# A change to a kernel

A Trainium2 kernel in raw Bass. Each change is traced through the code before it is run; then its result is given, and at the end why.

## The inputs

The reference program's inputs, by name, type and shape:

~~~text
x: float32 [64, 64, 256]
ctx_1024: float32 [64, 256, 256]
mask_Bx1x1xS2_bk0: bool [64, 1, 1, 256]
L0_xattn_Wq: float32 [256, 256]
L0_xattn_Wk: float32 [256, 256]
L0_xattn_Wv: float32 [256, 256]
L0_xattn_Wo: float32 [256, 256]
L0_xattn_rel_bias: float32 [16, 32]
L0_attn_norm_g: float32 [256]
L0_attn_norm_b: float32 [256]
L0_attn_Wq: float32 [256, 1024]
L0_attn_Wkv: float32 [256, 2048]
L0_attn_q_scale: float32 [64]
L0_attn_k_scale: float32 [64]
L0_attn_null_kv: float32 [16, 4, 64]
L0_attn_Wout: float32 [1024, 256]
L0_ffn_wi: float32 [1024, 256]
L0_ffn_bi: float32 [1024]
L0_ffn_wo: float32 [256, 1024]
L0_ffn_bo: float32 [256]
L0_ffn_lora_A: float32 [8, 16, 256]
L0_ffn_lora_B: float32 [8, 1024, 16]
L0_ffn_gate_w: float32 [8, 256]
L0_ffn_gate_b: float32 [8]
~~~

## The kernel

This version passes the check below. Parts that the changes do not touch are left out, as marked.

~~~python
from contextlib import ExitStack
import numpy as np
import concourse.bass as bass
from concourse import mybir
F32, F16 = mybir.dt.float32, mybir.dt.float16
I32, U8 = mybir.dt.int32, mybir.dt.uint8
ALU = mybir.AluOpType
ACT = mybir.ActivationFunctionType
AX = mybir.AxisListType.X
P = 128
B, TQ, TK, D = 64, 64, 256, 256
BU = P // TQ
UNITS = B // BU
KD = D // P
XH, XD = 16, D // 16
XPAIRS = XH // 2
XTILES = BU * XPAIRS
NBUCKET, DIAGS = 32, TQ + TK
AH, AD, NNULL = 16, 64, 2
# ... lines 20 to 31 left out
TURN_LAG = 3
PV_LAG = 2
QUAD = 4
S_BUFS, PT_BUFS = TURN_LAG + 1, 2 * QUAD
SLOTS = range(-14, 2 * (XTILES + TURN_LAG + PV_LAG))
SLOT = dict(
# ... lines 38 to 47 left out
    dve_x_residual=(-12,), dve_x_split_turned=(-14,), dve_a_residual=(-9,), dve_x_split_k=(-14, -14),
    dve_x_spread_q=(-13,), dve_f_stats=(-7,), dve_a_stats=(-11, -10), dve_f_norm=(-6,), dve_a_norm=(-11, -8),
    dve_f_split_turned=(-3,), dve_a_split_turned=(-8, 0), dve_a_lengths=(2, 4), dve_a_unit=(8, 10),
# ... lines 51 to 57 stand in the diff
PER_UNIT = dict(
    x_loaded=16, ctx_loaded=16, mask_loaded=16, out_stored=16,
# ... lines 60 to 67 stand in the diff
    aq_turned=2, aq_spread=2, ak_turned=2, ak_placed=2, as_done=4, as_biased=4, a_soft=10,
    a_exp=2, ap_turned=4, ap_copied=4, apv_done=2, apv_hi=2, apv_copied=2, ao_done=1, x2_ready=1,
    f_kept=1, f_stats=2, f_rstd=2, f_normed=1, f_turned=1, f_turned_copied=2, z_done=1,
# ... lines 71 to 73 left out
ONCE = ("consts", "rel_loaded", "first_consts", "table_stored", "table_loaded", "set_pe", "set_act", "set_dve", "set_pool",
        "half", "staged0", "staged1", "split_hi", "split_lo")
def constants():
    r = np.arange(DIAGS) - (TQ - 1)
    far = 8 + sum((np.abs(r) >= t).astype(np.int64) for t in (12, 16, 23, 32, 46, 64, 91))
    bucket = (r > 0) * 16 + np.where(np.abs(r) < 8, np.abs(r), far)
    onehot = (bucket[None, :] == np.arange(NBUCKET)[:, None]).astype(np.float32)
    start = 2.0 ** (-2.0 ** (-(np.log2(AH) - 3)))
    slopes = np.array([start * start ** i for i in range(AH)], dtype=np.float32)
    q = np.arange(TQ)[:, None]
    col = np.concatenate([NNULL + np.arange(TQ), np.arange(NNULL)])[None, :]
    dist = -np.abs(col - (q + NNULL)).astype(np.float32)
    alibi = slopes[None, :, None] * dist[:, None, :]
# ... lines 87 to 100 stand in the diff
            return ctx.enter_context(nc.sbuf_tensor(name, shape, dt))
        def bank(name):
            return ctx.enter_context(nc.psum_tensor(name, [P, 512], F32))
        sem = {n: ctx.enter_context(nc.semaphore(n)) for n in (*PER_UNIT, *ONCE)}
        def at(name, u, k):
            return u * PER_UNIT[name] + k
        def seen(u):
            return not isinstance(u, int) or u >= 0
# ... lines 109 to 119 left out
        f_wi, f_wo = split("f_wi", [P, KD, FF]), split("f_wo", [P, FC, D])
        f_loraB, f_zw = split("f_loraB", [P, FF]), split("f_zw", [P, KD, P + E])
        f_bi, f_bis = sb("f_bi", [BIAS_ROWS, 2 * P]), sb("f_bis", [BIAS_ROWS, 2 * P], F16)
# ... lines 123 to 129 stand in the diff
        reltab = sb("reltab", [XH, DIAGS])
        bias = sb("bias", [P, XPAIRS, TK])
        nulls = sb("nulls", [AH * NNULL, AD])
        null_sq = sb("null_sq", [AH * NNULL, AD])
        null_len, half = sb("null_len", [AH * NNULL, 2]), sb("half", [P, 2 * AH])
        x_ld, x_res, x_n = sb("x_ld", [P, D]), sb("x_res", [P, D]), sb("x_n", [P, D])
        ctxT, mask32, negm = sb("ctxT", [P, KD, BU, TK]), sb("mask32", [32, BU * TK // 4], I32), sb("negm", [32, BU * TK], F16)
        x_st, x_mv, x_rs = sb("x_st", [P, 6]), sb("x_mv", [P, 2]), sb("x_rs", [P, 2])
        ctxS, xnT = split("ctxS", [P, KD, BU * TK]), split("xnT", [P, KD, P])
        qT, kT = split("qT", [P, KD, BU, 2, TQ]), sb("kT", [P, KD, 2, BU, TK], F16)
        v = sb("v", [P, BU * 2, D])
# ... lines 141 to 149 stand in the diff
        a_st, a_mv, a_rs = sb("a_st", [P, 2, 6]), sb("a_mv", [P, 2, 2]), sb("a_rs", [P, 2, 2])
        aT = split("aT", [P, KD, P])
        a_nT, anT = sb("a_nT", [P, KD, P]), split("anT", [P, KD, P])
# ... lines 153 to 159 left out
        akT = sb("akT", [P, APAIRS, BU, AK])
        av = sb("av", [AK, BU, INNER])
# ... lines 162 to 175 left out
        ps_s = [bank("ps_s0"), bank("ps_s1")]
        ps_t = [bank("ps_t0"), bank("ps_t1")]
        ps_o = bank("ps_o")
# ... lines 179 to 187 left out
        def due(name, s):
            return [n for n, slot in enumerate(SLOT[name]) if slot == s]
# ... lines 190 to 210 left out
        def _(sp):
            def load(u):
                if seen(u - 1):
                    sp.wait_ge(sem["x_normed"], lone(sp, "x_normed", u - 1, 1))
                if seen(u - 1):
                    sp.wait_ge(sem["x_kept"], lone(sp, "x_kept", u - 1, 1))
                sp.dma_start(x_ld[:], io["x"][bass.ts(u, P), :]).then_inc(sem["x_loaded"], 16)
                if seen(u - 1):
                    sp.wait_ge(sem["mask_scaled"], lone(sp, "mask_scaled", u - 1, 1))
                sp.dma_start(mask32[:], io["mask"][bass.ts(u, 1), :].broadcast_to([32, BU * TK // 4])).then_inc(sem["mask_loaded"], 16)
            def load_ctx(u):
                if seen(u - 1):
                    sp.wait_ge(sem["ctx_split"], lone(sp, "ctx_split", u - 1, 2))
                if seen(u - 1):
                    sp.wait_ge(sem["v_done"], lone(sp, "v_done", u - 1, 2))
                sp.dma_start(ctxT[:].rearrange("p c b k -> p (c b k)"),
                             io["ctxT"][bass.ts(u, P), :]).then_inc(sem["ctx_loaded"], 16)
            def stack_mask(u):
                sp.wait_ge(sem["mask_scaled"], lone(sp, "mask_scaled", u, 1))
                if seen(u - 1):
                    sp.wait_ge(sem["scores_done"], lone(sp, "scores_done", u - 1, XTILES))
                sp.dma_start(kst[MASK_ROW:P].rearrange("p n b k -> p n (b k)"),
                             negm[:].unsqueeze(1).broadcast_to([32, XPAIRS, BU * TK])).then_inc(sem["mask_stacked"], 16)
            def get(to, hbm, first, name):
                rows = to.shape[0]
# ... lines 236 to 238 left out
            def stack_k_out(u):
                if seen(u - 1):
                    sp.wait_ge(sem["k_stacked"], lone(sp, "k_stacked", u - 1, 32))
                sp.wait_ge(sem["k_copied"], lone(sp, "k_copied", u, 2))
                sp.dma_start(k_hbm.ap().rearrange("g k p n -> p (g k) n"),
                             kT[:].rearrange("p g k b n -> p (g k) (b n)")).then_inc(sem["k_out"], 16)
            def stack_q_out(u):
                if seen(u - 1):
                    sp.wait_ge(sem["q_stacked"], lone(sp, "q_stacked", u - 1, 32))
                for k, done in enumerate(("q_hi", "q_spread")):
                    sp.wait_ge(sem[done], lone(sp, done, u, 1))
                    sp.dma_start(q_hbm.ap()[:, k].rearrange("g p n -> p g n"),
                                 qT[:, k].rearrange("p g b h q -> p g (b h q)")).then_inc(sem["q_out"], 16)
            def stack_k_in(u):
                if seen(u - 1):
                    sp.wait_ge(sem["scores_done"], lone(sp, "scores_done", u - 1, XTILES))
                sp.wait_ge(sem["k_out"], lone(sp, "k_out", u, 16))
                get(kst[0:32], k_hbm, 0, "k_stacked")
                get(kst[32:96], k_hbm, 0, "k_stacked")
            def stack_q_in(u):
                if seen(u - 1):
                    sp.wait_ge(sem["scores_done"], lone(sp, "scores_done", u - 1, XTILES))
                sp.wait_ge(sem["q_out"], lone(sp, "q_out", u, 32))
                get(qst[0:64], q_hbm, 0, "q_stacked")
                get(qst[64:96], q_hbm, 0, "q_stacked")
            def const(dst, src):
                sp.dma_start(dst, src).then_inc(sem["consts"], 16)
                const.n += 1
            const.n = 0
            def piece(n):
                if n >= 2:
                    sp.wait_ge(sem["split_lo"], n - 1)
                name, first, cols, _ = pieces[n]
                src = io[name][:, first:first + cols].rearrange("(c p) n -> p c n", p=P)
                to = staged(n)[0].rearrange("p (c n) -> p c n", n=cols)
                sp.dma_start(to, src).then_inc(sem["staged1" if n % 2 else "staged0"], 16)
            sp.dma_start(relT[:], io["relT"]).then_inc(sem["rel_loaded"], 16)
            sp.dma_start(onehot[:], io["c_onehot"]).then_inc(sem["rel_loaded"], 16)
            load(0)
            load_ctx(0)
# ... lines 279 to 285 stand in the diff
            for n in range(2, X_PIECES):
                piece(n)
            sp.wait_ge(sem["table_stored"], 16)
            for h2 in range(2):
                src = bass.AP(table_ap.tensor, h2 * TQ * DIAGS + TQ - 1,
                              [[DIAGS - 1, TQ], [2 * TQ * DIAGS, XPAIRS], [1, TK]])
                sp.dma_start(bias[h2 * TQ:(h2 + 1) * TQ, :, :], src).then_inc(sem["table_loaded"], 16)
            const(nulls[:], io["null_k"])
            const(av[TQ:AK, 0, :], io["null_v"])
            const(av[TQ:AK, 1, :], io["null_v"])
            sp.wait_ge(sem["half"], 2)
            const(f_bi[0:4, :], io["f_bi"])
            const(f_bi[32:BIAS_ROWS, :], io["f_bi"])
            const(f_chunk[:], io["c_chunk"])
            const(f_bo2[:], io["f_bo"].partition_broadcast(P))
            const(f_gb[:], io["f_gb"].partition_broadcast(P))
            const(lower[:], io["c_lower"])
            const(a_g[:], io["a_g"])
            const(a_b[:], io["a_b"])
            for h2 in range(2):
                const(a_qs[h2 * AD:(h2 + 1) * AD, :], io["a_qs"])
                const(a_ks[h2 * AD:(h2 + 1) * AD, :], io["a_ks"])
            const(alibi[:], io["c_alibi"])
            assert const.n == N_CONST
            def step(i, do_x, do_a, do_f):
                if do_x:
# ... lines 312 to 323 left out
                if do_f:
                    u = i - 2
                    sp.wait_ge(sem["out_ready"], lone(sp, "out_ready", u, 1))
                    sp.dma_start(out[bass.ts(u, P), :], f_out[:]).then_inc(sem["out_stored"], 16)
            steps(sp, step)
            sp.wait_ge(sem["out_stored"], 16 * UNITS)
        ALL_CONST = 16 * N_CONST
        @block.tensor
        def _(pe):
            mm, turn = nc.tensor.matmul, nc.tensor.transpose
            def mm3(to, left, right, start, stop, **flags):
                mm(to, left(0), right(0), start=start, stop=False, **flags)
                mm(to, left(0), right(1), start=False, stop=False, **flags)
                return mm(to, left(1), right(0), start=False, stop=stop, **flags)
            def setup_table():
                pe.wait_ge(sem["rel_loaded"], 32)
                mm(ps_s[0][0:XH, 0:DIAGS], relT[:], onehot[:], start=True, stop=True)\
                    .then_inc(sem["set_pe"], 1)
                pe.wait_ge(sem["set_dve"], 1)
            def setup_nulls():
                pe.wait_ge(sem["consts"], ALL_CONST)
                pe.wait_ge(sem["set_pool"], 3)
                turn(ps_a[0][0:AD, 0:AH * NNULL], nulls[:], ident[0:32, 0:32])\
                    .then_inc(sem["set_pe"], 1)
                pe.wait_ge(sem["set_act"], 1)
            def x_k(u, g):
                if isinstance(u, int) and u == 0:
# ... lines 351 to 358 stand in the diff
                last.then_inc(sem["k_done"], 1)
            def x_v(u, n):
                if isinstance(u, int) and u == 0:
                    pe.wait_ge(sem["split_lo"], 2)
                if seen(u - 1):
                    pe.wait_ge(sem["probs_copied"], at("probs_copied", u - 1, XTILES - 1 + n))
# ... lines 365 to 371 left out
            def x_turn(u):
# ... lines 373 to 375 left out
                for c in range(KD):
                    last = turn(ps_f[:, c * P:(c + 1) * P], x_n[:, c * P:(c + 1) * P], ident[:])
# ... lines 378 to 388 left out
            def x_scores(u, t):
# ... lines 390 to 395 left out
                elif t >= 2:
                    pe.wait_ge(sem["biased"], at("biased", u, t - 1))
# ... lines 398 to 404 stand in the diff
                    pe.wait_ge(sem["probs_copied"], at("probs_copied", u, t - 1))
                for c in range(2):
                    last = turn(ps_t[t % 2][:, c * P:(c + 1) * P], S[:, t % S_BUFS, c * P:(c + 1) * P], ident[:])
                last.then_inc(sem["probs_turned"], 1)
            def x_pv(u, n):
                b, g = n // KD, n % KD
                pe.wait_ge(sem["probs_copied"], at("probs_copied", u, QUAD * (n + 1)))
# ... lines 412 to 415 left out
                o = ps_o[:, (g * BU + b) * P:(g * BU + b + 1) * P]
                for c in range(2):
                    for p4 in range(QUAD):
                        pair = QUAD * g + p4
# ... lines 420 to 425 stand in the diff
                    last = mm3(ps_o[:, 0:D], lambda k: oT[:, k, g].rearrange("p b q -> p (b q)"),
                               lambda k: wo[:, k, g, :], g == 0, g == KD - 1)
                last.then_inc(sem["xo_done"], 1)
            def a_turn(u, n):
# ... lines 430 to 436 left out
                for c in range(KD):
                    last = turn(ps_a[0][:, (n * KD + c) * P:(n * KD + c + 1) * P],
                                src[:, c * P:(c + 1) * P], ident[:])
# ... lines 440 to 563 left out
            pe.wait_ge(sem["first_consts"], 32)
            pe.wait_ge(sem["half"], 4)
            def step(i, do_x, do_a, do_f):
# ... lines 567 to 571 left out
                for s in SLOTS:
# ... lines 573 to 614 left out
                    if do_f:
                        for n in due("pe_f_first", s):
                            f_first(uf, n)
                        for n in due("pe_f_second", s):
                            f_second(uf, n)
# ... lines 620 to 625 stand in the diff
                        if s % 2 == 1 and 0 <= t - TURN_LAG < XTILES:
                            x_turn_probs(i, t - TURN_LAG)
                        if s % 2 == 1 and 0 <= t - TURN_LAG - PV_LAG and (t - TURN_LAG - PV_LAG) % QUAD == QUAD - 1:
                            x_pv(i, (t - TURN_LAG - PV_LAG) // QUAD)
            steps(pe, step)
        @block.scalar
        def _(act):
            go = nc.scalar.activation
            def setup_nulls():
# ... lines 635 to 637 left out
                for h2 in range(2):
                    for b in range(BU):
                        last = go(akT[h2 * AD:(h2 + 1) * AD, :, b, TQ:AK], src[:, h2], ACT.Copy)
                last.then_inc(sem["set_act"], 1)
            def split_hi(n):
                act.wait_ge(sem["staged1" if n % 2 else "staged0"], 16 * (n // 2 + 1))
                src, hi, _ = staged(n)
                go(hi, src, ACT.Copy, scale=UP).then_inc(sem["split_hi"], 1)
            def x_split_ctx(u):
# ... lines 647 to 649 left out
                go(ctxS[:, 0].rearrange("p c n -> p (c n)"), ctxT[:].rearrange("p c b k -> p (c b k)"),
                   ACT.Copy).then_inc(sem["ctx_split"], 1)
            def x_copy_turned(u):
                act.wait_ge(sem["x_turned"], at("x_turned", u, 1))
                go(xnT[:, 0].rearrange("p c t -> p (c t)"), ps_f[:, 0:2 * P], ACT.Copy)\
                    .then_inc(sem["x_turned_copied"], 1)
            def x_copy_k(u, g):
# ... lines 657 to 660 left out
                go(kT[:, g, 0].rearrange("p b k -> p (b k)"), ps_s[g][:], ACT.Copy, scale=DOWN)\
                    .then_inc(sem["k_hi"], 1)
            def x_spread_q(u):
# ... lines 664 to 666 left out
                q = ps_f[:, 256:512].rearrange("p (n q) -> p n q", q=TQ)
                for h2 in range(2):
                    rows = slice(h2 * 64, h2 * 64 + 64)
                    last = go(qT[rows, 0, :, :, h2].rearrange("p g b q -> p (g b) q"), q[rows], ACT.Copy, scale=DOWN)
# ... lines 671 to 676 stand in the diff
                act.wait_ge(sem["probs_turned"], at("probs_turned", u, t + 1))
                if t % QUAD == 0:
                    n = t // QUAD
                    if n >= 2:
                        act.wait_ge(sem["pv_done"], at("pv_done", u, n - 1))
                    elif seen(u - 1):
                        act.wait_ge(sem["pv_done"], at("pv_done", u - 1, XTILES // QUAD - 1 + n))
                go(pT[:, t % PT_BUFS].rearrange("p c m -> p (c m)"), ps_t[t % 2][:, 0:2 * P], ACT.Copy)\
                    .then_inc(sem["probs_copied"], 1)
            def x_copy_v(u, n):
                if n == 0:
                    if seen(u - 1):
                        act.wait_ge(sem["pv_done"], at("pv_done", u - 1, XTILES // QUAD))
# ... lines 690 to 707 stand in the diff
                if n == 0:
                    if seen(u - 1):
                        act.wait_ge(sem["av_done"], at("av_done", u - 1, 2))
                    go(aT[:, 0].rearrange("p c t -> p (c t)"), ps_a[0][:, 0:2 * P], ACT.Copy)\
                        .then_inc(sem["ax_split"], 1)
                else:
                    if seen(u - 1):
                        act.wait_ge(sem["aq_done"], at("aq_done", u - 1, 2))
                    for c in range(KD):
                        last = go(a_nT[:, c, :], ps_a[0][:, (2 + c) * P:(3 + c) * P], ACT.Identity,
                                  bias=a_b[:, c:c + 1], scale=a_g[:, c:c + 1])
                    last.then_inc(sem["a_turned_copied"], 1)
                    act.wait_ge(sem["a_turned_copied"], at("a_turned_copied", u, 1))
                    go(anT[:, 0].rearrange("p c t -> p (c t)"), a_nT[:].rearrange("p c t -> p (c t)"), ACT.Copy)\
                        .then_inc(sem["an_split"], 1)
            def a_copy_raw(u, which, n):
# ... lines 724 to 728 left out
                go(a_raw[:, which, 8 * n:8 * n + 8, :].rearrange("p h d -> p (h d)"),
                   ps_a[1 - n][:], ACT.Copy, scale=DOWN).then_inc(sem[copied], 1)
                if seen(u - 1) and n == 0:
                    act.wait_ge(sem["a_sumsq"], at("a_sumsq", u - 1, which + 1))
                go(a_sq[:, which, 8 * n:8 * n + 8, :].rearrange("p h d -> p (h d)"),
                   ps_a[1 - n][:], ACT.Square, scale=DOWN).then_inc(sem["a_squared"], 1)
            def a_copy_v(u, n):
# ... lines 736 to 739 left out
                for b in range(BU):
                    go(av[0:TQ, b, n * 512:(n + 1) * 512], ps_a[1 - n][b * TQ:(b + 1) * TQ, :],
                       ACT.Copy, scale=DOWN).then_inc(sem["av_copied"], 1)
            def a_exp(u, half):
                act.wait_ge(sem["a_soft"], at("a_soft", u, 2 * half + 2))
                s = aS[:, 8 * half:8 * half + 8, :].rearrange("p h k -> p (h k)")
                go(s, s, ACT.Exp).then_inc(sem["a_exp"], 1)
            def a_copy_probs(u, n):
# ... lines 748 to 751 left out
                go(apT[:, 4 * n:4 * n + 4, :].rearrange("k h t -> k (h t)"), ps_a[(n + 1) % 2][0:AK, :],
                   ACT.Copy).then_inc(sem["ap_copied"], 1)
# ... lines 754 to 788 left out
            def a_spread(u, n):
# ... lines 790 to 793 left out
                for h2 in range(2):
                    rows = slice(h2 * AD, (h2 + 1) * AD)
# ... lines 796 to 798 left out
            def step(i, do_x, do_a, do_f):
# ... lines 800 to 805 left out
                for s in SLOTS:
# ... lines 807 to 849 left out
                    if do_x:
                        t = s // 2
                        if s % 2 == 0 and 0 <= t < XTILES:
# ... lines 853 to 865 stand in the diff
        def _(dve):
            tt, ts, stt = nc.vector.tensor_tensor, nc.vector.tensor_scalar, nc.vector.scalar_tensor_tensor
            def setup_table():
                dve.wait_ge(sem["set_pe"], 1)
                nc.vector.tensor_copy(reltab[:], ps_s[0][0:XH, 0:DIAGS]).then_inc(sem["set_dve"], 1)
            def setup():
                dve.wait_ge(sem["consts"], ALL_CONST)
                tt(a_qk[:], a_qs[:], a_ks[:], ALU.mult).then_inc(sem["set_dve"], 1)
                dve.wait_ge(sem["set_dve"], 2)
                ts(a_qk[:], a_qk[:], 8.0, None, ALU.mult).then_inc(sem["set_dve"], 1)
                dve.wait_ge(sem["set_pool"], 1)
                nc.vector.tensor_reduce(null_len[:, 0:1], null_sq[:], AX, ALU.add)\
                    .then_inc(sem["set_dve"], 1)
                ts(f_bo2[:], f_bo2[:], 2.0, None, ALU.mult).then_inc(sem["set_dve"], 1)
                ts(f_bis[:], f_bi[:], UP, None, ALU.mult).then_inc(sem["set_dve"], 1)
                dve.wait_ge(sem["set_dve"], 6)
                stt(f_bis[32:BIAS_ROWS, :], f_bi[32:BIAS_ROWS, :], UP, f_bis[32:BIAS_ROWS, :], ALU.mult, ALU.subtract)\
                    .then_inc(sem["set_dve"], 1)
            def split_lo(n):
                dve.wait_ge(sem["split_hi"], n + 1)
                src, hi, lo = staged(n)
                stt(lo, src, UP, hi, ALU.mult, ALU.subtract).then_inc(sem["split_lo"], 1)
# ... lines 888 to 891 left out
            def norm(src, dst, mv, rs):
                return ts(dst, src, mv[:, 0:1], rs[:, 1:2], ALU.subtract, ALU.mult)
# ... lines 894 to 901 left out
            def rest(to, of, less):
                return tt(to, of, less, ALU.subtract)
            def x_split_turned(u):
                dve.wait_ge(sem["x_turned_copied"], at("x_turned_copied", u, 1))
                flat = [xnT[:, k].rearrange("p c t -> p (c t)") for k in range(2)]
                rest(flat[1], ps_f[:, 0:2 * P], flat[0]).then_inc(sem["x_turned_copied"], 1)
            def x_spread_q(u):
                dve.wait_ge(sem["q_hi"], at("q_hi", u, 1))
                q = ps_f[:, 256:512].rearrange("p (n q) -> p n q", q=TQ)
                for h2 in range(2):
                    rows = slice(h2 * 64, h2 * 64 + 64)
                    hi, lo = (qT[rows, k, :, :, h2].rearrange("p g b q -> p (g b) q") for k in range(2))
                    last = stt(lo, q[rows], DOWN, hi, ALU.mult, ALU.subtract)
                last.then_inc(sem["q_spread"], 1)
            def x_split_k(u, g):
                dve.wait_ge(sem["k_hi"], at("k_hi", u, g + 1))
                hi, lo = (kT[:, g, k].rearrange("p b k -> p (b k)") for k in range(2))
                stt(lo, ps_s[g][:], DOWN, hi, ALU.mult, ALU.subtract).then_inc(sem["k_copied"], 1)
            def x_bias(u, t):
                b, pair = t // XPAIRS, t % XPAIRS
                dve.wait_ge(sem["scores_done"], lone(dve, "scores_done", u, t + 1))
                if t >= S_BUFS:
                    dve.wait_ge(sem["probs_turned"], lone(dve, "probs_turned", u, t - S_BUFS + 1))
                elif seen(u - 1):
                    dve.wait_ge(sem["probs_turned"], lone(dve, "probs_turned", u - 1, last_user(t, S_BUFS) + 1))
                nc.vector.tensor_tensor_reduce(
# ... lines 928 to 947 stand in the diff
                if seen(u - 1):
                    dve.wait_ge(sem["a_kept"], at("a_kept", u - 1, 1))
                if seen(u - 1):
                    dve.wait_ge(sem["a_normed"], at("a_normed", u - 1, 1))
                stt(x1[:], ps_o[:, 0:D], DOWN, x_res[:], ALU.mult, ALU.add).then_inc(sem["x1_ready"], 1)
# ... lines 953 to 965 left out
            def a_split_turned(u, n):
                if n == 0:
                    dve.wait_ge(sem["ax_split"], at("ax_split", u, 1))
                    rest(aT[:, 1].rearrange("p c t -> p (c t)"), ps_a[0][:, 0:2 * P],
                         aT[:, 0].rearrange("p c t -> p (c t)")).then_inc(sem["ax_split"], 1)
                else:
                    dve.wait_ge(sem["an_split"], at("an_split", u, 1))
                    rest(anT[:, 1], a_nT[:], anT[:, 0]).then_inc(sem["an_split"], 1)
# ... lines 974 to 982 left out
            def a_place_keys(u, n):
# ... lines 984 to 987 left out
                nc.vector.tensor_copy(
                    akT[:, 4 * n:4 * n + 4, :, 0:TQ],
                    ps_a[1 - n][:].rearrange("p (j b t) -> p j b t", j=4, b=BU)).then_inc(sem["ak_placed"], 1)
            def a_bias(u, n):
# ... lines 992 to 995 left out
                tt(aS[:, 4 * n:4 * n + 4, :], ps_a[(n + 1) % 2][:, 0:4 * AK].rearrange("p (h k) -> p h k", h=4),
                   alibi[:, 4 * n:4 * n + 4, :], ALU.add).then_inc(sem["as_biased"], 1)
# ... lines 998 to 1004 left out
            def a_softmax_end(u, part):
                h = slice(8 * part, 8 * part + 8)
                dve.wait_ge(sem["a_exp"], at("a_exp", u, part + 1))
                nc.vector.tensor_reduce(a_sum[:, h], aS[:, h, :], AX, ALU.add).then_inc(sem["a_soft"], 1)
                dve.wait_ge(sem["a_soft"], at("a_soft", u, 4 + 3 * part + 1))
                nc.vector.reciprocal(a_sum[:, h], a_sum[:, h]).then_inc(sem["a_soft"], 1)
# ... lines 1011 to 1013 left out
            def a_split_pv(u, n):
                dve.wait_ge(sem["apv_hi"], at("apv_hi", u, n + 1))
                hi, lo = (aoT[:, k, 4 * n:4 * n + 4, :].rearrange("p c t -> p (c t)") for k in range(2))
                rest(lo, ps_a[1 - n][:], hi).then_inc(sem["apv_copied"], 1)
            def a_residual(u):
# ... lines 1019 to 1024 left out
                stt(x2[:], ps_a[1][:, 0:D], DOWN, a_res[:], ALU.mult, ALU.add).then_inc(sem["x2_ready"], 1)
# ... lines 1026 to 1033 left out
            def f_split_turned(u):
                dve.wait_ge(sem["f_turned_copied"], at("f_turned_copied", u, 1))
                flat = [fT[:, k].rearrange("p c t -> p (c t)") for k in range(2)]
                rest(flat[1], ps_f[:, 0:2 * P], flat[0]).then_inc(sem["f_turned_copied"], 1)
            def f_split_z(u):
                dve.wait_ge(sem["z_turned_copied"], at("z_turned_copied", u, 1))
                flat = [zT[:, k].rearrange("p n t -> p (n t)") for k in range(2)]
                rest(flat[1], ps_f[:, 0:2 * P], flat[0]).then_inc(sem["z_turned_copied"], 1)
            def f_logits(u):
# ... lines 1043 to 1045 left out
                ts(z[:, 0:P], ps_f[:, 0:P], DOWN, None, ALU.mult).then_inc(sem["z_copied"], 1)
                stt(g_s[:], ps_f[:, P:P + E], DOWN, f_gb[:], ALU.mult, ALU.add).then_inc(sem["route"], 1)
# ... lines 1048 to 1050 left out
            def f_route(u):
                dve.wait_ge(sem["f_exp"], at("f_exp", u, 1))
                nc.vector.reciprocal(g_1[:, 2:3], g_1[:, 1:2]).then_inc(sem["route"], 1)
                dve.wait_ge(sem["route"], at("route", u, 3))
                ts(g_s[:], g_e[:], g_1[:, 2:3], None, ALU.mult).then_inc(sem["route"], 1)
# ... lines 1056 to 1059 left out
                tt(g_eq[:], other, mine, ALU.is_equal).then_inc(sem["route"], 1)
                dve.wait_ge(sem["route"], at("route", u, 5))
                tt(g_eq[:], g_eq[:], lower[:], ALU.mult).then_inc(sem["route"], 1)
                dve.wait_ge(sem["route"], at("route", u, 6))
                tt(g_gt[:], g_gt[:], g_eq[:], ALU.add).then_inc(sem["route"], 1)
                dve.wait_ge(sem["route"], at("route", u, 7))
                nc.vector.tensor_reduce(g_rank[:], g_gt[:], AX, ALU.add).then_inc(sem["route"], 1)
# ... lines 1067 to 1077 left out
                for n in range(2):
                    tt(zr[:, n], zs, g_sel[:, n, :].unsqueeze(2).broadcast_to([P, E, R]), ALU.mult)\
                        .then_inc(sem["z_routed"], 1)
                dve.wait_ge(sem["z_routed"], at("z_routed", u, 2))
                tt(zr[:, 2], zr[:, 1], zr[:, 0], ALU.subtract).then_inc(sem["z_routed"], 1)
            def f_second(u, n):
                dve.wait_ge(sem["hid_second"], at("hid_second", u, n + 1))
                h = f_h[:, 4 * n:4 * n + 4, :].rearrange("p c t -> p (c t)")
                stt(h, ps_f[:], 0.0, h, ALU.max, ALU.add).then_inc(sem["hid_ready"], 1)
            def f_split_hid(u, n):
                dve.wait_ge(sem["hid_hi"], at("hid_hi", u, n + 1))
                c = slice(4 * n, 4 * n + 4)
                stt(hT[:, 1, c, :], f_h[:, c, :], DOWN, hT[:, 0, c, :], ALU.mult, ALU.subtract)\
                    .then_inc(sem["hid_split"], 1)
            def f_final(u):
# ... lines 1093 to 1095 left out
                stt(f_out[:], ps_f[:, 0:D], DOWN, f_bo2[:], ALU.mult, ALU.add).then_inc(sem["y_sum"], 1)
                dve.wait_ge(sem["y_sum"], at("y_sum", u, 1))
                dve.wait_ge(sem["f_kept"], at("f_kept", u, 1))
                stt(f_out[:], f_out[:], g_1[:, 3:4], f_res[:], ALU.mult, ALU.add)\
                    .then_inc(sem["out_ready"], 1)
            setup_table()
            x_stats(0)
            split_lo(0)
# ... lines 1104 to 1111 stand in the diff
                for s in SLOTS:
                    if do_a:
                        for n in due("dve_x_residual", s):
                            x_residual(ua)
                    if do_x:
# ... lines 1117 to 1171 left out
                    if ahead:
                        for n in due("dve_x_stats", s):
                            x_stats(i + 1)
                        for n in due("dve_x_norm", s):
                            x_norm(i + 1)
                    if do_x:
# ... lines 1178 to 1185 stand in the diff
                    x_merge(i)
            steps(dve, step)
        @block.gpsimd
        def _(pool):
            tt, ts = nc.gpsimd.tensor_tensor, nc.gpsimd.tensor_scalar
            def setup():
                pool.memset(half[:], -0.5).then_inc(sem["half"], 1)
                pool.memset(f_bi[:], 0.0).then_inc(sem["half"], 1)
                pool.wait_ge(sem["half"], 2)
                pool.memset(qst[MASK_ROW:P], KEEP).then_inc(sem["half"], 1)
# ... lines 1196 to 1210 stand in the diff
                ts(rs[:, 0:1], mv[:, 1:2], EPS, None, ALU.add).then_inc(sem[done], 1)
                pool.wait_ge(sem[done], lone(pool, done, u, 2 * k + 1))
                tt(rs[:, 1:2], rs[:, 0:1], half[:, 0:1], ALU.pow).then_inc(sem[done], 1)
# ... lines 1214 to 1217 left out
            def x_split_ctx(u):
                pool.wait_ge(sem["ctx_split"], lone(pool, "ctx_split", u, 1))
                tt(ctxS[:, 1].rearrange("p c n -> p (c n)"), ctxT[:].rearrange("p c b k -> p (c b k)"),
# ... lines 1221 to 1226 left out
            def x_mask(u):
# ... lines 1228 to 1230 left out
                ts(negm[:], mask32[:].bitcast(U8), KEEP, -KEEP, ALU.mult, ALU.add).then_inc(sem["mask_scaled"], 1)
# ... lines 1232 to 1240 left out
            def a_length(u, which):
# ... lines 1242 to 1245 left out
                ts(ln, ln, 1e-24, None, ALU.max).then_inc(sem["a_len"], 1)
                pool.wait_ge(sem["a_len"], lone(pool, "a_len", u, 2 * which + 1))
                tt(ln, ln, half[:, 0:AH], ALU.pow).then_inc(sem["a_len"], 1)
# ... lines 1249 to 1294 left out
def kernel(**inputs):
# ... lines 1296 to 1321 left out
    io = {k: nc.dram_tensor("in_" + k, val.shape, mybir.dt.from_np(val.dtype), kind="ExternalInput").ap()
# ... lines 1323 to 1327 left out
~~~

## The check

Each version is built for the chip and then run in the instruction-level simulator with its race detector on. The run must end, and the outputs must be finite and agree with the reference within bounds. A version can fail by a data race, a semaphore race, a deadlock, NaN or inf, wrong values, a read of memory that it has not written, or a refusal by the build. The simulator fills memory that was never written with NaN and refuses most reads of bytes that still belong to an earlier tile.

## Change 1, to the kernel above

~~~diff
--- before.py
+++ after.py
@@ -51,7 +51,8 @@
     dve_a_place_keys=(10, 12), dve_a_bias=(17, 17, 18, 20), dve_a_softmax_top=(17, 21),
     dve_a_softmax_end=(21, 21), dve_a_split_pv=(38, 41), dve_f_logits=(2,), dve_f_route=(3,),
     dve_f_split_z=(6,), dve_f_second=(15, 21), dve_f_split_hid=(27, 36), dve_f_final=(41,), dve_x_stats=(31,),
-    dve_x_norm=(33,),
+    dve_x_norm=(33,), dve_x_inv=(33,), pe_x_turn_inv=(34,), act_x_copy_inv=(35,), pe_x_spread_inv=(37,),
+    act_x_copy_weights=(38,),
     pool_f_rstd=(6,), pool_a_rstd=(-1, 0), pool_a_length=(22, 29), pool_x_keep=(-5,), pool_a_keep=(16,),
     pool_f_keep=(1,), pool_x_rstd=(35,), pool_x_mask=(16,), pool_x_split_ctx=(40,),
 )
@@ -60,8 +61,8 @@
     x_stats=2, x_rstd=2, x_normed=1, x_kept=1, x_turned=1, x_turned_copied=2, ctx_split=2, q_done=1,
     q_hi=1, q_spread=1, k_done=2, k_hi=2, k_copied=2, v_done=2, v_copied=2, mask_scaled=1, mask_stacked=16,
     k_out=16, q_out=32, k_stacked=32, q_stacked=32,
-    scores_done=XTILES, biased=XTILES, exp_done=XTILES, recip_done=XTILES, probs_ready=XTILES,
-    probs_turned=XTILES, probs_copied=XTILES, pv_done=XTILES // QUAD, merge_a=1, merge_b=2, merged=2, xo_done=1,
+    scores_done=XTILES, biased=XTILES, exp_done=XTILES, inv_ready=1, inv_turned=1, inv_copied=1, weights_done=1, weights_copied=1,
+    probs_turned=XTILES, probs_copied=XTILES, pv_done=XTILES // QUAD, weighted=1, summed=1, merged=2, xo_done=1,
     x1_ready=1,
     a_kept=1, a_stats=4, a_rstd=4, a_normed=2, a_turned=2, a_turned_copied=1, ax_split=2, an_split=2, aq_done=2, ak_done=2,
     av_done=2, aq_copied=2, ak_copied=2, av_copied=4, a_squared=4, a_sumsq=2, a_len=4, a_unit=2,
@@ -87,14 +88,16 @@
     alibi = np.where((col > q + NNULL)[:, None, :], np.float32(-MASKED), alibi)
     alibi = np.tile(alibi, (BU, 1, 1)).astype(np.float32)
     row = np.arange(P)
-    parity = (row[:, None] // XD % 2 == np.arange(2)[None, :]).astype(np.float32)
+    tile, half = np.arange(P)[:, None, None, None], np.arange(2)[None, None, :, None]
+    place = np.arange(XTILES // QUAD)[None, :, None, None]
+    pick = ((tile // QUAD == place) & (tile % QUAD == row // 32) & (row // XD % 2 == half)).astype(np.float32)
     lower = np.tile((np.arange(E)[None, :] < np.arange(E)[:, None]).astype(np.float32)[None],
                     (P, 1, 1))
     chunk = np.zeros((BIAS_ROWS, 4, P), dtype=np.float16)
     for j in range(4):
         chunk[[j, 32 + j], j, :] = 1
     return dict(c_chunk=chunk, c_ident=np.eye(P, dtype=np.float32), c_onehot=onehot, c_alibi=alibi,
-                c_parity=parity, c_lower=lower)
+                c_pick=pick, c_lower=lower)
 def build(nc, io, out):
     with ExitStack() as ctx:
         def sb(name, shape, dt=F32):
@@ -123,7 +126,7 @@
         f_chunk = sb("f_chunk", [BIAS_ROWS, 4, P], F16)
         f_bo2, f_gb = sb("f_bo2", [P, D]), sb("f_gb", [P, E])
         ident, alibi = sb("ident", [P, P]), sb("alibi", [P, AH, AK])
-        parity = sb("parity", [P, 2])
+        pick = sb("pick", [P, XTILES // QUAD, 2, P])
         lower = sb("lower", [P, E, E])
         a_g, a_b, a_qs, a_ks = sb("a_g", [P, KD]), sb("a_b", [P, KD]), sb("a_qs", [P, 1]), sb("a_ks", [P, 1])
         relT, onehot = sb("relT", [NBUCKET, XH]), sb("onehot", [NBUCKET, DIAGS])
@@ -141,9 +144,11 @@
         qst = sb("qst", [P, XPAIRS, BU, 2 * TQ], F16)
         kst = sb("kst", [P, XPAIRS, BU, TK], F16)
         S = sb("S", [P, S_BUFS, TK])
-        x_nmx, x_sum, x_inv = sb("x_nmx", [P, XTILES]), sb("x_sum", [P, XTILES]), sb("x_inv", [P, XTILES])
+        x_nmx, x_sum, x_inv = sb("x_nmx", [P, XTILES]), sb("x_sum", [P, XTILES]), sb("x_inv", [P, P])
+        x_invT, weights = sb("x_invT", [P, P]), sb("weights", [P, 2 * BU * 2 * TQ])
         pT = sb("pT", [P, PT_BUFS, 2, P])
-        o_half, o_sum = sb("o_half", [P, KD, BU, TQ]), sb("o_sum", [P, KD, BU, TQ])
+        o_all = sb("o_all", [P, KD, BU, 2, TQ])
+        o_sum = o_all[:, :, :, 0, :]
         oT = split("oT", [P, KD, BU, TQ])
         x1 = sb("x1", [P, D])
         a_res, a_x, a_n = sb("a_res", [P, D]), sb("a_x", [P, D]), sb("a_n", [P, D])
@@ -279,7 +284,7 @@
             piece(0)
             piece(1)
             sp.dma_start(ident[:], io["c_ident"]).then_inc(sem["first_consts"], 16)
-            sp.dma_start(parity[:], io["c_parity"]).then_inc(sem["first_consts"], 16)
+            sp.dma_start(pick[:], io["c_pick"]).then_inc(sem["first_consts"], 16)
             sp.wait_ge(sem["set_dve"], 1)
             sp.dma_start(table_ap, reltab[:].unsqueeze(1).broadcast_to([XH, TQ, DIAGS]))\
                 .then_inc(sem["table_stored"], 16)
@@ -351,8 +356,10 @@
                     pe.wait_ge(sem["split_lo"], 1)
                 if g == 0:
                     pe.wait_ge(sem["ctx_split"], at("ctx_split", u, 2))
-                if seen(u - 1):
-                    pe.wait_ge(sem["biased"], at("biased", u - 1, XTILES - 1 + g))
+                if seen(u - 1) and g == 0:
+                    pe.wait_ge(sem["biased"], at("biased", u - 1, XTILES - 1))
+                if seen(u - 1) and g == 1:
+                    pe.wait_ge(sem["weights_copied"], at("weights_copied", u - 1, 1))
                 for c in range(KD):
                     last = mm3(ps_s[g][:], lambda k: wk[:, k, c, g * P:(g + 1) * P],
                                lambda k: ctxS[:, k, c, :], c == 0, c == KD - 1)
@@ -398,7 +405,7 @@
                 mm(ps_s[t % 2][:, 0:TK], qst[:, pair, b, :], kst[:, pair, b, :], start=True, stop=True)\
                     .then_inc(sem["scores_done"], 1)
             def x_turn_probs(u, t):
-                pe.wait_ge(sem["probs_ready"], at("probs_ready", u, t + 1))
+                pe.wait_ge(sem["exp_done"], at("exp_done", u, t + 1))
                 if t < 2:
                     pe.wait_ge(sem["v_copied"], at("v_copied", u, t + 1))
                 else:
@@ -420,6 +427,19 @@
                         last = mm(o[32 * p4:32 * p4 + 32, :], v[:, 2 * b + c, pair * 32:(pair + 1) * 32],
                                   pT[:, (QUAD * n + p4) % PT_BUFS, c, :], start=(c == 0), stop=(c == 1))
                 last.then_inc(sem["pv_done"], 1)
+            def x_turn_inv(u):
+                pe.wait_ge(sem["inv_ready"], at("inv_ready", u, 1))
+                pe.wait_ge(sem["biased"], at("biased", u, XTILES))
+                turn(ps_s[1][:, 0:P], x_inv[:], ident[:]).then_inc(sem["inv_turned"], 1)
+            def x_spread_inv(u):
+                pe.wait_ge(sem["inv_copied"], at("inv_copied", u, 1))
+                for h2 in range(2):
+                    for b in range(BU):
+                        for g in range(KD):
+                            n = ((g * BU + b) * 2 + h2) * TQ
+                            last = mm(ps_s[1][:, n:n + TQ], pick[:, b * KD + g, h2, :],
+                                      x_invT[:, h2 * TQ:(h2 + 1) * TQ], start=True, stop=True)
+                last.then_inc(sem["weights_done"], 1)
             def x_out(u):
                 pe.wait_ge(sem["merged"], at("merged", u, 2))
                 for g in range(KD):
@@ -620,6 +640,11 @@
                         for n in due("pe_f_y", s):
                             f_y(uf)
                     if do_x:
+                        for n in due("pe_x_turn_inv", s):
+                            x_turn_inv(i)
+                        for n in due("pe_x_spread_inv", s):
+                            x_spread_inv(i)
+                    if do_x:
                         t = s // 2
                         if s % 2 == 0 and 0 <= t < XTILES:
                             x_scores(i, t)
@@ -671,6 +696,9 @@
                 last.then_inc(sem["q_hi"], 1)
             def x_exp(u, t):
                 act.wait_ge(sem["biased"], at("biased", u, t + 1))
+                if t == 0:
+                    if seen(u - 1):
+                        act.wait_ge(sem["inv_ready"], at("inv_ready", u - 1, 1))
                 go(S[:, t % S_BUFS, :], S[:, t % S_BUFS, :], ACT.Exp, bias=x_nmx[:, t:t + 1], scale=-1.0,
                    accum_out=x_sum[:, t:t + 1]).then_inc(sem["exp_done"], 1)
             def x_copy_probs(u, t):
@@ -690,18 +718,19 @@
                 act.wait_ge(sem["v_done"], at("v_done", u, n + 1))
                 go(v[:, 2 * n:2 * n + 2, :].rearrange("p t d -> p (t d)"), ps_t[n][:], ACT.Copy,
                    scale=DOWN).then_inc(sem["v_copied"], 1)
+            def x_copy_inv(u):
+                act.wait_ge(sem["inv_turned"], at("inv_turned", u, 1))
+                go(x_invT[:], ps_s[1][:, 0:P], ACT.Copy).then_inc(sem["inv_copied"], 1)
+            def x_copy_weights(u):
+                act.wait_ge(sem["weights_done"], at("weights_done", u, 1))
+                if seen(u - 1):
+                    act.wait_ge(sem["weighted"], at("weighted", u - 1, 1))
+                go(weights[:], ps_s[1][:], ACT.Copy).then_inc(sem["weights_copied"], 1)
             def x_merge(u):
-                act.wait_ge(sem["pv_done"], at("pv_done", u, XTILES // QUAD))
-                if seen(u - 1):
-                    act.wait_ge(sem["merge_b"], at("merge_b", u - 1, 2))
-                o = ps_o[:].rearrange("p (g b h q) -> p g b h q", g=KD, b=BU, h=2)
-                go(o_half[:].rearrange("p g b q -> p (g b) q"),
-                   o.rearrange("p g b h q -> p (g b) h q")[:, :, 0, :],
-                   ACT.Copy, scale=parity[:, 0:1]).then_inc(sem["merge_a"], 1)
-                act.wait_ge(sem["merge_b"], at("merge_b", u, 2))
+                act.wait_ge(sem["summed"], at("summed", u, 1))
                 if seen(u - 1):
                     act.wait_ge(sem["xo_done"], at("xo_done", u - 1, 1))
-                go(oT[:, 0].rearrange("p g b q -> p (g b q)"), o_sum[:].rearrange("p g b q -> p (g b q)"),
+                go(oT[:, 0].rearrange("p g b q -> p (g b) q"), o_sum.rearrange("p g b q -> p (g b) q"),
                    ACT.Copy).then_inc(sem["merged"], 1)
             def a_copy_turned(u, n):
                 act.wait_ge(sem["a_turned"], at("a_turned", u, n + 1))
@@ -853,13 +882,16 @@
                             x_exp(i, t)
                         if s % 2 == 1 and 0 <= t - TURN_LAG < XTILES:
                             x_copy_probs(i, t - TURN_LAG)
+                        for n in due("act_x_copy_inv", s):
+                            x_copy_inv(i)
+                        for n in due("act_x_copy_weights", s):
+                            x_copy_weights(i)
                 if do_x:
                     x_merge(i)
             split_hi(0)
             x_split_ctx(0)
             for n in range(1, X_PIECES):
                 split_hi(n)
-            act.wait_ge(sem["first_consts"], 32)
             act.wait_ge(sem["half"], 4)
             steps(act, step)
         @block.vector
@@ -928,20 +960,21 @@
                     out=S[:, t % S_BUFS, :], in0=ps_s[t % 2][:, 0:TK], in1=bias[:, pair, :], scale=-1.0,
                     scalar=BIG, op0=ALU.add, op1=ALU.min, accum_out=x_nmx[:, t:t + 1])\
                     .then_inc(sem["biased"], 1)
-            def x_scale(u, t):
-                dve.wait_ge(sem["exp_done"], at("exp_done", u, t + 1))
-                nc.vector.reciprocal(x_inv[:, t:t + 1], x_sum[:, t:t + 1]).then_inc(sem["recip_done"], 1)
-                dve.wait_ge(sem["recip_done"], at("recip_done", u, t + 1))
-                ts(S[:, t % S_BUFS, :], S[:, t % S_BUFS, :], x_inv[:, t:t + 1], None, ALU.mult)\
-                    .then_inc(sem["probs_ready"], 1)
+            def x_invert(u):
+                dve.wait_ge(sem["exp_done"], at("exp_done", u, XTILES))
+                if seen(u - 1):
+                    dve.wait_ge(sem["inv_turned"], at("inv_turned", u - 1, 1))
+                nc.vector.reciprocal(x_inv[:, 0:XTILES], x_sum[:]).then_inc(sem["inv_ready"], 1)
             def x_merge(u):
-                dve.wait_ge(sem["merge_a"], at("merge_a", u, 1))
-                o = ps_o[:].rearrange("p (g b h q) -> p g b h q", g=KD, b=BU, h=2)
-                for g in range(KD):
-                    stt(o_sum[:, g], o[:, g, :, 1, :], parity[:, 1:2], o_half[:, g], ALU.mult, ALU.add)\
-                        .then_inc(sem["merge_b"], 1)
+                dve.wait_ge(sem["weights_copied"], at("weights_copied", u, 1))
+                dve.wait_ge(sem["pv_done"], at("pv_done", u, XTILES // QUAD))
+                tt(o_all[:].rearrange("p g b h q -> p (g b h q)"), ps_o[:], weights[:], ALU.mult)\
+                    .then_inc(sem["weighted"], 1)
+                dve.wait_ge(sem["weighted"], at("weighted", u, 1))
+                halves = [o_all[:, :, :, h2].rearrange("p g b q -> p (g b) q") for h2 in range(2)]
+                tt(halves[0], halves[0], halves[1], ALU.add).then_inc(sem["summed"], 1)
                 dve.wait_ge(sem["merged"], at("merged", u, 1))
-                rest(oT[:, 1], o_sum[:], oT[:, 0]).then_inc(sem["merged"], 1)
+                rest(oT[:, 1].rearrange("p g b q -> p (g b) q"), halves[0], oT[:, 0].rearrange("p g b q -> p (g b) q")).then_inc(sem["merged"], 1)
             def x_residual(u):
                 dve.wait_ge(sem["xo_done"], at("xo_done", u, 1))
                 dve.wait_ge(sem["x_kept"], at("x_kept", u, 1))
@@ -1104,8 +1137,8 @@
             x_norm(0)
             for n in range(1, X_PIECES):
                 split_lo(n)
-            dve.wait_ge(sem["first_consts"], 32)
             dve.wait_ge(sem["table_loaded"], 32)
+            dve.wait_ge(sem["half"], 5)
             def step(i, do_x, do_a, do_f):
                 ua, uf = i - 1, i - 2
                 ahead = do_x and not (isinstance(i, int) and i + 1 >= UNITS)
@@ -1178,8 +1211,8 @@
                         t = s // 2
                         if s % 2 == 0 and 0 <= t < XTILES:
                             x_bias(i, t)
-                        if s % 2 == 1 and 0 <= t - 1 < XTILES:
-                            x_scale(i, t - 1)
+                        for n in due("dve_x_inv", s):
+                            x_invert(i)
                 if isinstance(i, int) and i == 0:
                     setup()
                 if do_x:
@@ -1196,15 +1229,17 @@
                 pool.wait_ge(sem["half"], 3)
                 pool.memset(qT[:], 0.0).then_inc(sem["half"], 1)
                 pool.wait_ge(sem["half"], 4)
+                pool.memset(x_inv[:], 0.0).then_inc(sem["half"], 1)
+                pool.wait_ge(sem["half"], 5)
             def setup_nulls():
                 pool.wait_ge(sem["consts"], ALL_CONST)
                 tt(null_sq[:], nulls[:], nulls[:], ALU.mult).then_inc(sem["set_pool"], 1)
                 pool.memset(qz[:], 0.0).then_inc(sem["set_pool"], 1)
                 pool.wait_ge(sem["set_dve"], 4)
                 ts(null_len[:, 1:2], null_len[:, 0:1], 1e-24, None, ALU.max).then_inc(sem["half"], 1)
-                pool.wait_ge(sem["half"], 5)
+                pool.wait_ge(sem["half"], 6)
                 tt(null_len[:, 1:2], null_len[:, 1:2], half[0:32, 0:1], ALU.pow).then_inc(sem["half"], 1)
-                pool.wait_ge(sem["half"], 6)
+                pool.wait_ge(sem["half"], 7)
                 ts(nulls[:], nulls[:], null_len[:, 1:2], None, ALU.mult).then_inc(sem["set_pool"], 1)
             def rstd(u, mv, rs, stats, done, k):
                 pool.wait_ge(sem[stats], lone(pool, stats, u, 2 * k + 2))
~~~

### Trace

1. The diff, hunk by hunk.
- SLOT: new slots dve_x_inv 33, pe_x_turn_inv 34, act_x_copy_inv 35, pe_x_spread_inv 37, act_x_copy_weights 38.
- PER_UNIT: `recip_done`, `probs_ready`, `merge_a`, `merge_b` go; `inv_ready`, `inv_turned`, `inv_copied`, `weights_done`, `weights_copied`, `weighted`, `summed` come, 1 each.
- constants and buffers: `pick` [128,4,2,128] replaces `parity`; `x_inv` becomes [P,P]; new `x_invT`, `weights` [P,512], `o_all`; `o_sum` is half 0 of `o_all`.
- SP: loads `pick` on `first_consts`.
- PE: `x_k` g=1 waits on `weights_copied`; `x_turn_probs` waits on `exp_done`; new `x_turn_inv`, `x_spread_inv` into `ps_s[1]`.
- ACT: `x_exp` t=0 waits on `inv_ready`; new `x_copy_inv`, `x_copy_weights`; `x_merge` shortened; `first_consts` wait removed.
- DVE: `x_invert` replaces `x_scale`; `x_merge` rewritten; `half` 5 wait replaces `first_consts` wait.
- Pool: memset of `x_inv`; `half` counts shifted by one.

2. Numbers. BU=2, UNITS=32, KD=2, XPAIRS=8, XTILES=16, S_BUFS=4, PT_BUFS=8, SLOTS -14..41. Scores, bias and exp of tile t sit at slot 2t (last 30), turns at 2t+7 (last 37), `x_pv` n at 17, 25, 33, 41.

3. Do the values agree? `pick`: tile (128,1,1,1), place (1,4,1,1), half (1,1,2,1), row (128,) broadcast to (128,4,2,128), the buffer's shape. `x_invT[t, m]` is 1/sum of tile t, score row m = h2*64+q (the `bias` load lays out rows so). `x_pv` n=b*KD+g writes rows 32*p4.. from tile 4n+p4 into columns (g*BU+b)*128. The spread matmul gives out[row, q] = `x_invT`[4*place+row//32, h2*64+q] where row//16%2==h2, else 0, with place `b * KD + g`, at column ((g*BU+b)*2+h2)*64. For g=1, b=0, h2=1: place 1, column 320, matching `ps_o` block 256..383, second half. Rows 16..127 of `pick` are zero. Normalising after PV is linear, and adding the halves does what `parity` did. Exp subtracts the row maximum, so each sum is at least 1 and the reciprocal is finite.

4. Zero times unwritten? Columns 16..127 of `x_inv` come from `pool.memset(x_inv[:], 0.0)`; DVE waits `half` 5 before its steps, and the turn waits `inv_ready` from DVE. `half` in setup: the printed increments give 1, 2, 3 (qst), 4 (qT), 5 (x_inv); `setup_nulls` adds 6 and 7 and waits on 6 and 7. Each step is waited on by Pool, so counts are unambiguous. PE and ACT still wait 4 for `qT`.

5. `ps_s[1]` within a unit. Last scores t=15 are read by `x_bias`; `x_turn_inv` waits `biased` 16. `x_copy_inv` waits `inv_turned`; `x_spread_inv` waits `inv_copied`; `x_copy_weights` waits `weights_done`, carried by the last matmul, and the Trainium skill, TensorE: Matmul & The Clock Gate, states matmuls complete in program order. Eight `start=True` matmuls on disjoint columns clear only bits, and nothing accumulates. Next unit: `x_k` g=1 waits `weights_copied` u-1, which lies behind `biased` 16 through the chain. Closed.

6. `S` without `x_scale`. Bias (DVE) → `biased` → exp (ACT) → `exp_done` → turn (PE) → `probs_turned` → bias of t+4. Complete chain.

7. `x_sum`, `x_nmx`, `x_inv`, `x_invT`, `weights`.
- `x_sum`: read after `exp_done` 16; rewritten by exp t=0 after `inv_ready` u-1, later tiles behind that wait.
- `x_nmx[:, t]` of u is written after DVE has passed `x_invert(u-1)`'s wait on `exp_done` 16.
- `x_inv` rewrite waits `inv_turned` u-1.
- `x_invT` rewrite in u+1 follows ACT's wait on `weights_done` u at slot 38.
- `weights` rewrite waits `weighted` u-1.
- `pick` and `ident` are read by PE only in the printed lines, behind `first_consts` 32.

8. Deadlock? DVE 33 needs ACT 30; PE 34 needs DVE 33; ACT 35 needs PE 34; PE 37 needs ACT 35; ACT 38 needs PE 37. In ACT slot 35 `x_copy_probs` t=14 needs the PE turn at 35, which follows `x_turn_inv` at 34. In PE slot 37 the spread precedes turn 15, which needs `probs_copied` 14, long done. The merge: DVE `summed` → ACT `merged` 1 → DVE `merged` 2. All point forward; no cycle.

9. `ps_o`. The removed ACT copy waited `pv_done` 4; DVE `x_merge` now carries that wait. PE `x_out` waits `merged` 2, after the DVE read. The waits of the next `x_pv` (lines 412 to 415) are left out; it follows `x_out` on PE. `tt(o_all, ps_o, weights)` has one PSUM input, legal on DVE. The add has both SBUF inputs starting at partition 0.

10. `o_all` across units: who read it last in u-1? ACT's copy to `oT[:, 0]`, whose `merged` 1 DVE waited on. Then DVE's own `rest(oT[:, 1], halves[0], oT[:, 0])`, incrementing `merged` to 2. In u, DVE's `tt(o_all...)` overwrites half 0. Is that read ordered before it? `x_out(u-1)` on PE waits `merged` 2 and increments `xo_done`; DVE `x_residual(u-1)` at slot -12 of step u waits `xo_done`, ahead of `x_merge(u)`. In a step with `do_x` and u≥1, `ua = u-1` is live. A semaphore chain closes it. Inside the merge, `weighted` orders the product before the add.

11. Same-engine read after write in `rest`: the add writes `halves[0]`, increments `summed`; ACT waits it, increments `merged`; DVE waits `merged` 1. Ordered. `oT[:, 1]` rewrite: ACT waited `xo_done` u-1 before `merged` 1.

12. Shapes of the strided views. `o_all[:, :, :, 0, :]` has steps g 256, b 128, q 1; `(g b)` merges to step 128, count 4, giving [128,4,64]. `oT[:, k]` as `p (g b) q` is [128,4,64]. `weights` is 2*2*2*64=512, one full bank. The turn is a 128×128 fp32 like the others with `ident`.

13. Space. Added per partition: `pick` 4096, `x_inv` +448, `x_invT` 512, `weights` 2048, `o_all` 2048 against the former 2048, `parity` -8: about 7.1 KB. Many allocations are left out, so the total cannot be formed. Semaphores rise by three net (seven in, four out). The wide `x_inv` and the reuse of `o_all` add no further space.

14. `inv_ready` as seen by ACT: `at("inv_ready", u-1, 1)` = u, one incrementer, DVE. `merged` has two incrementers, strictly alternating through the waits in steps 8 and 11. The final state: unit 31 waits `weights_copied` 31 in `x_k`, reached at slot 38 of the prior step; the slot of `x_k` is left out, but `dve_x_split_k` at -14 places it in its own step.

15. Weighing. No fault was found in the printed lines. The riskiest new access is the reuse of `ps_s[1]` for the inverse sums, closed in front by `pe.wait_ge(sem["biased"], at("biased", u, XTILES))` and behind by the `weights_copied` wait in `x_k`. Residual risks: SBUF growth of 7 KB against an unknown total, and left-out lines that may name removed items. The forecast is a pass.

Verdict before the run: it passes the check (chance of passing: 77 in 100).

### Result

The version passed the check. It also gave the right result on a Trainium2 chip.

## Why change 1 passed

A near version failed with a data race:

~~~text
PsumBankConflict: PSUM bank conflict (core 0): PE WRITE(ps_s1) and the earlier PE WRITE(ps_s1) both use PSUM bank 1, partitions 0-31, and nothing orders them: the earlier instruction is PE instruction #123 and engine PE is only synchronized with PE instructions through #122. PSUM collision: two Tensor Engine matmuls from different row tiles (stationary operands at SBUF partitions 0 and 32, tiling mode 32x128) write the same PSUM bank quadrant (partitions 0-127 and 0-127) without ordering. The PE array runs different row tiles of one tiling mode concurrently; on trn2 this is NRT error 1004 (PSUM_COLLISION) at 4 or more fp32 columns per matmul and silently wrong sums at 1-2 columns.
[cut]
~~~

From that version to this one (the hunks that bear on the fault; 3 others are left out):

~~~diff
--- before.py
+++ after.py
@@ -89,5 +89,7 @@
     alibi = np.tile(alibi, (BU, 1, 1)).astype(np.float32)
     row = np.arange(P)
-    pick = ((row[:, None, None] % 32 == row // 32) & (row // XD % 2 == np.arange(2)[:, None])).astype(np.float32)
+    tile, half = np.arange(P)[:, None, None, None], np.arange(2)[None, None, :, None]
+    place = np.arange(XTILES // QUAD)[None, :, None, None]
+    pick = ((tile // QUAD == place) & (tile % QUAD == row // 32) & (row // XD % 2 == half)).astype(np.float32)
     lower = np.tile((np.arange(E)[None, :] < np.arange(E)[:, None]).astype(np.float32)[None],
                     (P, 1, 1))
@@ -125,5 +127,5 @@
         f_bo2, f_gb = sb("f_bo2", [P, D]), sb("f_gb", [P, E])
         ident, alibi = sb("ident", [P, P]), sb("alibi", [P, AH, AK])
-        pick = sb("pick", [P, 2, P])
+        pick = sb("pick", [P, XTILES // QUAD, 2, P])
         lower = sb("lower", [P, E, E])
         a_g, a_b, a_qs, a_ks = sb("a_g", [P, KD]), sb("a_b", [P, KD]), sb("a_qs", [P, 1]), sb("a_ks", [P, 1])
@@ -435,7 +438,6 @@
                         for g in range(KD):
                             n = ((g * BU + b) * 2 + h2) * TQ
-                            rows = slice(32 * (b * KD + g), 32 * (b * KD + g) + 32)
-                            last = mm(ps_s[1][:, n:n + TQ], pick[rows, h2, :],
-                                      x_invT[rows, h2 * TQ:(h2 + 1) * TQ], start=True, stop=True)
+                            last = mm(ps_s[1][:, n:n + TQ], pick[:, b * KD + g, h2, :],
+                                      x_invT[:, h2 * TQ:(h2 + 1) * TQ], start=True, stop=True)
                 last.then_inc(sem["weights_done"], 1)
             def x_out(u):
@@ -963,6 +965,5 @@
                 if seen(u - 1):
                     dve.wait_ge(sem["inv_turned"], at("inv_turned", u - 1, 1))
-                nc.vector.reciprocal(x_inv[:].rearrange("p (n w) -> p n w", w=32)[:, :, 0:QUAD],
-                                     x_sum[:].rearrange("p (n w) -> p n w", w=QUAD)).then_inc(sem["inv_ready"], 1)
+                nc.vector.reciprocal(x_inv[:, 0:XTILES], x_sum[:]).then_inc(sem["inv_ready"], 1)
             def x_merge(u):
                 dve.wait_ge(sem["weights_copied"], at("weights_copied", u, 1))
~~~

The weakest place was `x_spread_inv`, eight back-to-back matmuls into the one bank `ps_s[1]` with no wait between them. The Trainium skill, PSUM — Partial Sum Buffer, states that different row tiles may not write one bank at the same time and that software must order them. The near version sliced both operands with `rows = slice(32 * (b * KD + g), ...)`, so its first two matmuls (g=0, g=1) had stationary operands at partitions 0 and 32. The message names those partitions, tiling mode 32x128 and bank 1; it gives PE instruction #123 as the earlier of the pair. The message and the skill page agree.

The passing line is `mm(ps_s[1][:, n:n + TQ], pick[:, b * KD + g, h2, :], x_invT[:, h2 * TQ:(h2 + 1) * TQ], ...)`. Both operands span all 128 partitions from partition 0, so all eight matmuls use the same row tile and program order suffices. The choice of tile moved into the data: `pick` became `[P, XTILES // QUAD, 2, P]`, zero in rows 16 to 127, and `x_inv[:, 0:XTILES]` puts the inverses in rows 0 to 15 of `x_invT`. The other columns of `x_inv` are zeroed by `pool.memset(x_inv[:], 0.0)`, so those products stay finite. The chip run also gave the right result.

The trace in hindsight. Steps 3 and 5 decided it, but step 5 closed the eight `ps_s[1]` matmuls on program order alone. It never checked that `pick[:, ...]` and `x_invT[:, ...]` start at partition 0 and span 128 rows, which keeps them in one row tile; that is the property the near version lacked. Steps 9 and 14 rested on left-out lines (the waits of `x_pv`, the slot of `x_k`), and step 13 left the space total open. The pass settles that the added SBUF fits and that no left-out line names a removed item.

To carry over. When a change adds several matmuls that write the same PSUM bank quadrant with nothing ordering them, check the start partition and row count of each stationary operand: slices at 0, 32, 64, 96 in one tiling mode are different row tiles that run concurrently and collide, while full 128-row operands stay in program order.
